# A change to a kernel

A Trainium2 kernel in raw Bass. Each change is traced through the code before it is run; then its result is given, and at the end why.

## The inputs

From the reference program:

~~~python
kernel_name = 'mk_perceiver_d2_seqx_r2_e4c3b0'
~~~

The reference program's inputs, by name, type and shape:

~~~text
x: float32 [1, 512, 512]
ctx_1024: float32 [1, 8192, 512]
mask_BxS2_bk0: bool [1, 8192]
mask_Bx1xSxS2_ik1: int32 [1, 1, 512, 8192]
L0_xattn_Wq: float32 [512, 512]
L0_xattn_bq: float32 [512]
L0_xattn_Wkv: float32 [1024, 512]
L0_xattn_bkv: float32 [1024]
L0_xattn_qn_w: float32 [32]
L0_xattn_qn_b: float32 [32]
L0_xattn_kn_w: float32 [32]
L0_xattn_kn_b: float32 [32]
L0_xattn_Wo: float32 [512, 512]
L0_xattn_bo: float32 [512]
L0_attn_w_qkv: float32 [512, 1536]
L0_attn_b_qkv: float32 [1536]
L0_attn_w_out: float32 [512, 512]
L0_attn_b_out: float32 [512]
L0_ffn_router: float32 [512, 8]
L0_ffn_W1: float32 [8, 512, 2048]
L0_ffn_W2: float32 [8, 2048, 512]
L1_xattn_Wq: float32 [512, 512]
L1_xattn_bq: float32 [512]
L1_xattn_Wk: float32 [512, 512]
L1_xattn_bk: float32 [512]
L1_xattn_Wv: float32 [512, 512]
L1_xattn_bv: float32 [512]
L1_xattn_Wo: float32 [512, 512]
L1_xattn_bo: float32 [512]
L1_attn_cantor_coords: float32 [1024]
L1_attn_Wq: float32 [512, 512]
L1_attn_Wk: float32 [512, 512]
L1_attn_Wv: float32 [512, 512]
L1_attn_Wo: float32 [512, 512]
L1_attn_bo: float32 [512]
L1_ffn_Wg: float32 [512, 8]
L1_ffn_W1: float32 [8, 512, 1024]
L1_ffn_W2: float32 [8, 1024, 512]
~~~

## The kernel

This version passes the check below. Parts that the changes do not touch are left out, as marked.

~~~python
import numpy as np
import concourse.bass as bass
from concourse import mybir
F32 = mybir.dt.float32
F32R = mybir.dt.float32r
BF16 = mybir.dt.bfloat16
I32 = mybir.dt.int32
U8 = mybir.dt.uint8
U32 = mybir.dt.uint32
ALU = mybir.AluOpType
ACT = mybir.ActivationFunctionType
AX = mybir.AxisListType
# ... lines 13 to 24 left out
class Queue:
    def __init__(self, name):
        self.name, self.items, self.stack = name, [], []
    def __call__(self, fn, tok=None, n=1):
        self.items.append(("op", fn, tok, n))
    def take(self, tok, n=1):
        assert tok.to == self.name, (tok.name, tok.to, self.name)
        self.items.append(("take", tok, n))
# ... lines 33 to 35 left out
    def give(self, tok, n=1):
        self.items.append(("give", tok, n))
# ... lines 38 to 124 left out
def build(nc, a, out, stop=99, dbg=None):
    q = {n: Queue(n) for n in ("pe", "act", "dve", "pool", "sp")}
    pe, act, dve, pool, sp = (q[n] for n in ("pe", "act", "dve", "pool", "sp"))
    toks = {}
    def T(name, to):
        if name not in toks:
            toks[name] = Tok(nc, name, to)
        assert toks[name].to == to, name
        return toks[name]
# ... lines 134 to 141 left out
    QST, KST, VT, RAW, CH, CL = 0, 32768, 65536, 73728, 81920, 90112
    PP, RR, AO, WK, WV, HL = 98304, 114688, 122880, 131072, 147456, 163840
# ... lines 144 to 165 left out
    wqh = sb("wqh", [128, 4, 512], F32R, KST)
    y0 = sb("y0", [128, 4, 512], F32, KST + 8192)
    wq0 = sb("wq0", [128, 4, 512], F32, AO)
# ... lines 169 to 171 left out
    wql = sb("wql", [128, 4, 512], F32R, AO)
    yth = sb("yth", [128, 4, 512], F32R, PP)
    ytl = sb("ytl", [128, 4, 512], F32R, PP + 8192)
# ... lines 175 to 210 left out
    load(wq0[:], a["L0_xattn_WqT"], T("ld_q", "dve"))
    load(bcol[:, 0:28], a["cols0"], T("ld_q", "dve"))
    load(bcol1[:], a["cols1"], T("ld_q", "dve"))
# ... lines 214 to 217 left out
    dve.give(T("dve_pe", "pe"))
    dve.give(T("dve_act", "act"))
    pe.take(T("dve_pe", "pe"))
# ... lines 221 to 224 left out
    def chain(fn, tok=dchain):
        dve(fn, tok)
        if tok is dchain:
            dve.take(dchain)
    class Steps:
        def __init__(self):
            self.given = self.taken = 0
        def __call__(self, fn):
            dve(fn, dchain)
# ... lines 234 to 248 left out
    def list_masks():
        neg = sm("neg", 128)
        chain(lambda e, R: e.tensor_scalar(neg[0:NT, :], keep64, 1.0, BIG, ALU.subtract, ALU.mult), T("neg", "sp"))
        dve.give(T("dve_pe", "pe"))
# ... lines 253 to 255 left out
    def list_rank():
        pe.take(T("dve_pe", "pe"))
        pe.take(fr[7])
        pe(lambda e, R: e.matmul(ps[0:NT, 7, 0:1], C["up"][0:NT, 0:NT], act64, start=True, stop=True), T("pe_dve", "dve"))
    def list_place():
# ... lines 261 to 263 left out
        chain(lambda e, R: e.tensor_scalar(o64[0:NT, :], C["iota"][0:NT, 0:NLIST], rank[0:NT, :], act64, ALU.is_equal, ALU.mult),
              T("dve_pe", "pe"))
    def list_sums():
        o64 = sm("o64", NLIST)
        pe.take(T("dve_pe", "pe"))
# ... lines 269 to 291 left out
    def load_lists(on=("pe", "act", "dve", "pool", "sp")):
        load_all("nl", lst[0:1, NLIST:NLIST + 1], 15, on)
        for n in ("pe", "act", "dve"):
            if n in on:
                q[n].load("full", lambda R: lst[0:1, NLIST + 2:NLIST + 3], 0, 1)
# ... lines 297 to 304 left out
    def split(src, hi, lo, ready, n, tok):
        split_high(src, hi, ready, n)
        split_low(src, hi, lo, tok)
    def split_high(src, hi, ready, n):
        if ready is not None:
            act.take(ready, n)
        act(lambda e, R: e.activation(hi, src, ACT.Copy), T("w_hi", "dve"))
    def split_low(src, hi, lo, tok):
        dve.take(T("w_hi", "dve"))
        dve(lambda e, R: e.tensor_tensor(lo, src, hi.bitcast(F32), ALU.subtract), tok)
    def center_weight(w, c):
        total = sm("wmean", 64)[:, 16 * c:16 * c + 16]
        v = w[:, c, :].rearrange("p (h d) -> p h d", d=HD)
        chain(lambda e, R: e.tensor_reduce(total, v, AX.X, ALU.add))
        dve(lambda e, R: e.scalar_tensor_tensor(out=v, in0=total.rearrange("p (a b) -> p a b", b=1).broadcast_to([128, 16, HD]), scalar=-1.0 / HD, in1=v,
                                                op0=ALU.mult, op1=ALU.add), T("w_c", "act"))
    class Norm:
        def __init__(self, y, yh, yl, banks):
            self.y, self.yh, self.yl, self.banks = y, yh, yl, banks
            self.st, self.mv, self.sd, self.rs = sm("ln_st", 24), sm("ln_mv", 8), sm("ln_sd", 4), sm("ln_rs", 4)
            self.m, self.r = [0] * 4, [0] * 4
        def moments(self, t, run):
            self.m[t] = run(lambda e, R: e.bn_stats(self.st[:, 6 * t:6 * t + 6], xs[:, t, :]))
        def deviation(self, t, run):
            run.need(self.m[t])
            dve(lambda e, R: e.bn_aggr(self.mv[:, 2 * t:2 * t + 2], self.st[:, 6 * t:6 * t + 6]), T("ln_v", "act"))
            act.take(T("ln_v", "act"))
            act(lambda e, R: e.activation(self.sd[:, t:t + 1], self.mv[:, 2 * t + 1:2 * t + 2], ACT.Sqrt, bias=eps5[:, 0:1]), T("ln_s", "dve"))
        def inverse(self, t, run):
            dve.take(T("ln_s", "dve"))
            self.r[t] = run(lambda e, R: e.reciprocal(self.rs[:, t:t + 1], self.sd[:, t:t + 1]))
        def normed(self, t, run):
            run.need(self.r[t])
            dve(lambda e, R: e.tensor_scalar(self.y[:, t, :], xs[:, t, :], self.mv[:, 2 * t:2 * t + 1], self.rs[:, t:t + 1], ALU.subtract, ALU.mult),
                T("ln_y", "pe"))
        def stats(self, t):
            run = Steps()
            self.moments(t, run)
            self.deviation(t, run)
        def scaled(self, t):
            run = Steps()
            self.inverse(t, run)
            self.normed(t, run)
        def turn(self, t):
            b = self.banks[t]
            pe.take(T("ln_y", "pe"))
            pe.take(fr[b])
            for c in range(4):
                pe(lambda e, R, c=c: e.transpose(ps[:, b, 128 * c:128 * c + 128], self.y[:, t, 128 * c:128 * c + 128], C["ident"]),
                   T("ln_t", "act") if c == 3 else None)
            act.take(T("ln_t", "act"))
            act(lambda e, R: e.activation(self.yh[:, :, 128 * t:128 * t + 128], ps[:, b, :].rearrange("p (c t) -> p c t", c=4), ACT.Copy),
                T("ln_rdy", "pe") if self.yl is None else T("ln_h", "dve"))
        def low(self, t):
            if self.yl is not None:
                dve.take(T("ln_h", "dve"))
                dve(lambda e, R: e.tensor_tensor(self.yl[:, :, 128 * t:128 * t + 128], ps[:, self.banks[t], :].rearrange("p (c t) -> p c t", c=4),
                                                 self.yh[:, :, 128 * t:128 * t + 128].bitcast(F32), ALU.subtract), T("ln_rdy", "pe"))
        def taken(self, t):
            pe.take(T("ln_rdy", "pe"))
            pe.give(fr[self.banks[t]])
# ... lines 366 to 374 left out
    class Heads:
        def __init__(self, wh, wl, xh, xl, bias, norm, dst, is_q, mask=False, slot=None, kept=None, more=None):
# ... lines 377 to 388 left out
        def products_of(self, g, b, low):
            if not low:
                pe.take(fr[b])
            cols = slice(128 * g, 128 * g + 128)
            ops = [(w[:, c, cols], x[c], c) for c in range(4) for w, x in (((self.wh, self.xl),) if low else ((self.wh, self.xh), (self.wl, self.xh)))]
            for i, (w, x, c) in enumerate(ops):
                pe(lambda e, R, w=w, x=x, i=i: e.matmul(ps[:, b, :], w, x, start=not low and i == 0, stop=low and i == 3, skip_group_check=True),
                   T("hp_ps", "act") if low and i == 3 else None)
# ... lines 397 to 421 left out
        def low(self, g, b):
            if not self.norm:
                s, bias = self.slot(g), self.bias[:, g:g + 1]
                dve.take(T("hp_hi", "dve"))
                chain(lambda e, R: e.scalar_tensor_tensor(out=place(s, self.more)[:, self.lo, :], in0=ps[:, b, :], scalar=bias,
                                                          in1=place(s, self.more)[:, 0, :].bitcast(F32), op0=ALU.add, op1=ALU.subtract))
                dve.give(T("hp_lo", "sp"))
                dve.give(fr[b])
# ... lines 430 to 435 left out
        def deviation(self, b, exp=True):
# ... lines 437 to 528 left out
    def split_chunk(k):
        if k == 0:
            act.take(T("ld_ctx", "act"), 16 * CHT)
        act(lambda e, R: e.activation(ch[:, k], raw[:, k], ACT.Copy), T("c_hi", "dve"))
# ... lines 533 to 549 left out
    def values_out(k, b):
        act.take(T("v_ps", "act"))
        act.take(T("vt_free", "act"))
        act(lambda e, R: e.activation(vt[:, k, :], ps[:, b, :], ACT.Copy), fr[b])
# ... lines 554 to 568 left out
    def shift_rows(g, row, done, banks=(), high=mh, low=ml):
        shift_high(g, banks, high)
        shift_low(g, row, done, high, low)
    def shift_high(g, banks=(), high=mh):
# ... lines 573 to 581 left out
        act(lambda e, R: e.activation(high[g][:], ps[0:4, 7, :], ACT.Copy, scale=-1.0), T("mx_h", "dve"))
    def shift_low(g, row, done, high=mh, low=ml):
        dve.take(T("mx_h", "dve"))
        chain(lambda e, R: e.scalar_tensor_tensor(out=low[g][:], in0=ps[0:4, 7, :], scalar=-1.0, in1=high[g][:].bitcast(F32),
# ... lines 586 to 589 left out
        for i, w in enumerate((high, low)):
# ... lines 591 to 605 left out
    def attend(before, after, mask=None, nt=CHT):
# ... lines 607 to 697 left out
                pe(lambda e, R, u=u, g=g: e.matmul(ps[:, u, :], kst[0:99, 4 * g + u, 3 * KT:4 * KT], qst[0:99, 4 * g + u, :], start=True, stop=True), T("qk", "act"))
                act.take(T("qk", "act"))
                exps(g % 2, u)
            if g:
                pe.take(fr[4 + (g - 1) % 2])
                weigh(g - 1, 3, (g - 1) % 2, True, True, None)
                sums_of(g - 1, (g - 1) % 2, T("s_ps", "dve"))
                add_out(g - 1)
        for u in range(4):
            pe.give(fr[u])
        dve.give(T("vt_free", "act"))
        for e in (pe, act, dve):
            e.end()
    def sums(g, rr=rr):
        pe.take(T("r_rdy", "pe"))
        for j in range(4):
            pe(lambda e, R, j=j: e.matmul(ps[32 * j:32 * j + 32, 6, :], C["og"][:, 32 * g:32 * g + 32], rr[:, j, :], start=False, stop=False,
                                          skip_group_check=True), T("rr_free", "dve") if j == 3 else None)
    def sums_of(g, x, tok):
        for j in range(4):
            pe(lambda e, R, j=j: e.matmul(ps[32 * j:32 * j + 32, 6, :], C["og"][:, 32 * g:32 * g + 32], pp[:, 4 * x + j, :], start=False, stop=False,
                                          skip_group_check=True), tok if j == 3 else None)
    zb = sm("zb", 128)[:].bitcast(BF16)
    zb2 = zb.rearrange("p (b n) -> p b n", b=1).broadcast_to([128, 2, 256])
    bcc = sm("bcc", 8)
    alive = nc.dram_tensor("alive_row", (1, S), F32).ap()
    xsave = nc.dram_tensor("xsave", (128, 4 * D), F32).ap()
    yrows = nc.dram_tensor("yrows", (S * 2 + 256, D), F32).ap()
    xrows = nc.dram_tensor("xrows", (S * 2 + 256, D), F32).ap()
    pool(lambda e, R: e.memset(zb, 0.0), T("zb_p", "pool"))
    for w in (rsh, rsl):
        pool(lambda e, R, w=w: e.memset(w[:].bitcast(F32), 0.0), T("zb_p", "pool"))
    pool.take(T("zb_p", "pool"), 3)
    pool.give(T("pool_dve", "dve"))
    def parts(w, h, l, ld, tok):
        pool.take(ld, 16)
        for k in range(5):
            if k < 4:
                pool(lambda e, R, k=k: e.tensor_copy(h[:, k], w[:, k]), T("ms", "pool"))
            if k:
                pool(lambda e, R, k=k - 1: e.tensor_tensor(l[:, k], w[:, k], h[:, k].bitcast(F32), ALU.subtract), T("ms", "pool") if k == 4 else None)
            if k < 4:
                pool.take(T("ms", "pool"))
        pool.take(T("ms", "pool"))
        pool.give(T(tok, "pe"))
    def center_keys(c):
        total = kmean[:, c % 2]
        v = wk0[:, c, :].rearrange("p (h d) -> p h d", d=HD)
        for w in (16, 8, 4, 2, 1):
            o = total[:, 0:256].rearrange("p (h d) -> p h d", d=16)[:, :, 0:w]
            x = v if w == 16 else total[:, 0:256].rearrange("p (h d) -> p h d", d=16)[:, :, 0:2 * w]
            pool(lambda e, R, o=o, x=x, w=w: e.tensor_tensor(o, x[:, :, 0:w], x[:, :, w:2 * w], ALU.add), T("ms", "pool"))
            pool.take(T("ms", "pool"))
        m = total[:, 0:256].rearrange("p (h d) -> p h d", d=16)[:, :, 0:1]
        pool(lambda e, R: e.tensor_scalar(m, m, -1.0 / HD, None, ALU.mult), T("ms", "pool"))
        pool.take(T("ms", "pool"))
        pool(lambda e, R: e.tensor_tensor(v, v, m.broadcast_to([128, 16, HD]), ALU.add), T("ld_w", "act"))
    def keys_high(c):
        act.take(T("ld_w", "act"))
        act(lambda e, R: e.activation(wkh[:, c], wk0[:, c], ACT.Copy), T("rx_rdy", "pool"))
    def keys_low(c):
        pool.take(T("rx_rdy", "pool"))
        pool(lambda e, R: e.tensor_tensor(wkl[:, c], wk0[:, c], wkh[:, c].bitcast(F32), ALU.subtract), T("wk_rdy", "pe"))
    def start0(norm, hq, hk):
        run = Steps()
        moments, deviation, inverse, normed = (lambda t, fn=fn: fn(t, run) for fn in (norm.moments, norm.deviation, norm.inverse, norm.normed))
        want(ACT.Sqrt)
        dve.take(T("ld_x0", "dve"), 16)
        moments(0)
        n = run(lambda e, R: e.tensor_copy(keep64, m8[:, 0:128]))
        deviation(0)
        run.need(n)
        n = run(lambda e, R: e.tensor_reduce(act64, keep64, AX.X, ALU.max))
        run.need(n)
        list_masks()
        store_masks()
        list_rank()
        dve.take(T("ld_x1", "dve"), 16)
        for fn, t in ((moments, 1), (inverse, 0), (moments, 2), (normed, 0), (deviation, 1)):
            fn(t)
# ... lines 778 to 792 stand in the diff
        load(conf[:], a["consts"][:, CB:CW].bitcast(F32), T("ld_c2", "dve"))
        for k in range(2):
            load(wr[:, 32 * k:32 * k + 32], a["L%d_router" % k], T("ld_c2", "dve"))
# ... lines 796 to 816 stand in the diff
            norm.taken(t)
        pe.take(T("dve_pe", "pe"))
        pe.take(fr[7])
        pe(lambda e, R: e.matmul(ps[:, 7, 0:8], C["blkb"], bcol[:, 0:8], start=True, stop=True), T("pe_dve", "dve"))
        dve.take(T("pe_dve", "dve"))
        chain(lambda e, R: e.tensor_tensor(bcc[:], bcol[:, 0:8], ps[:, 7, 0:8], ALU.subtract))
        dve.give(fr[7])
        dve.give(T("dve_act", "act"))
        for k in range(CHT):
            split_chunk(k)
            split_chunk_low(k)
        keys_high(1)
        keys_high(2)
        act.take(T("dve_act", "act"))
        dve.take(T("ld_c2", "dve"), 64)
        chain(lambda e, R: e.tensor_copy(conr[:], conf[:]))
        dve.take(T("pool_dve", "dve"))
        parts(wv0, wvh, wvl, T("ld_wv1", "pool"), "wv_rdy")
        for c in range(4):
            hq.products_by_row(c, (0, 1, 2, 3), T("wq_rdy", "pe"))
        chunk_taken()
        hk.products_by_row(0, KB, T("wk_rdy", "pe"))
        for g in range(4):
            hq.squares(g, g)
        act.give(T("wq_done", "sp"))
        keys_high(3)
        hq.drain(0, 0)
        hq.drain(1, 1)
        hq.deviation(0, False)
        hq.drain(2, 2)
        hq.drain(3, 3)
        act.give(T("ao_free", "pool"))
        hk.products_by_row(1, KB, T("wk_rdy", "pe"))
        hq.invert()
        for g in range(4):
            hq.scale(g, g)
        for c in range(2, 4):
            hk.products_by_row(c, KB, T("wk_rdy", "pe"))
        for g in range(4):
            hq.scaled(g, g)
            hq.part_high(g)
            if g:
                hq.part_low(g - 1)
        for g in range(4):
            hk.squares(g, KB[g])
        hq.part_low(3)
        pe.take(T("wv_rdy", "pe"))
        values(0, 0)
        hk.deviation(1, False)
        for g in range(4):
            hk.drain(g, KB[g])
        act.give(T("kst_ok", "sp"))
        hk.invert()
        values(1, 2)
        for g in range(4):
            hk.scale(g, KB[g])
        values(2, 3)
        for g in range(4):
            hk.scaled(g, KB[g])
            hk.part_high(g)
            if g:
                hk.part_low(g - 1)
# ... lines 879 to 884 stand in the diff
        hk1.products_of(0, 4, False)
    def start1(added, norm):
        def keys(g):
            if g:
                hk1.products_of(g, 4 + g, False)
            hk1.products_of(g, 4 + g, True)
        run = Steps()
        x = [0] * 4
        def whole(t):
            x[t] = added(t, run)
        def moments(t):
            run.need(x[t])
            dve.give(fr[t])
            norm.moments(t, run)
        deviation, inverse, normed = (lambda t, fn=fn: fn(t, run) for fn in (norm.deviation, norm.inverse, norm.normed))
        for fn, t in ((whole, 0), (whole, 1), (moments, 0), (whole, 2), (deviation, 0), (moments, 1), (whole, 3), (deviation, 1)):
            fn(t)
        keys(0)
        hk1.drain(0, 4)
        for fn, t in ((moments, 2), (inverse, 0), (deviation, 2), (moments, 3), (normed, 0), (inverse, 1), (deviation, 3), (normed, 1)):
            fn(t)
        hk1.low(0, 4)
        for fn, t in ((inverse, 2), (normed, 2), (inverse, 3), (normed, 3)):
            fn(t)
        dve.give(T("xs_rdy", "sp"))
        load_lists(("pe",))
        keys(1)
        keys(2)
        hk1.drain(1, 5)
        for t in range(4):
            norm.turn(t)
        hk1.drain(2, 6)
        keys(3)
        hk1.drain(3, 7)
        hk1.low(1, 5)
        for t in range(4):
            norm.low(t)
            if t == 2:
                hk1.low(2, 6)
        hk1.low(3, 7)
        for t in range(4):
            norm.taken(t)
        load_lists(("act", "dve", "pool"))
        load_mask(None)
        row_of(kst[97:99], 66, 2)
        for g in range(4):
            hk1.send(g, kc_free=False)
    KB, VB = (7, 4, 5, 6), (7, 4, 7, 5)
    def xattn(L, what):
        p = "L%d_xattn_" % L
        if L == 0:
            act.give(T("raw_free", "sp"))
            act.give(T("mk_free", "sp"))
            dve.give(T("kc_free", "act"))
            dve.give(T("pa_free", "act"), 8)
            for k in range(4):
                dve.give(T("hl%d" % k, "act"))
            dve.give(T("kq_free", "sp"), 4)
            dve.give(T("vt_free", "act"), 4)
            bias, bv = bcc, bcol[:, 8:12]
            qn, kn = (bcol[:, 12:13], bcol[:, 13:14]), (bcol[:, 14:15], bcol[:, 15:16])
        else:
            bias, bv, qn, kn = bcol1, bcol1[:, 8:12], None, None
        wh, yh = ((wqh, yth), (wqh1, yth1))[L]
        hq = Heads(wh, wql, [yh[:, c, :] for c in range(4)], [ytl[:, c, :] for c in range(4)], bias[:, 0:4], qn, qst, True, kept=rr,
                   slot=lambda g: (g + 2 * L) % 4, more=([hp[:, 0], hp[:, 1]], hp1)[L])
        hk = chunk_heads(bias[:, 4:8], kn) if L == 0 else hk1
        hk.slot, hk.more = hq.slot, hq.more
        hk.done = T("key_rdy", "pe")
        if L == 0:
            start0(what, hq, hk)
            sp.take(T("mrow", "sp"), 16)
            sp.take(T("mrow2", "sp"), 48)
            row_of(qst[96:97], 66, 1)
            sp.take(T("q1", "sp"), 16)
        else:
            start1(what, Norm(y01, yth1, ytl, (0, 1, 2, 3)))
        if L == 1:
            pe.take(T("wq_rdy", "pe"))
            for g in range(4):
                hq.project(g, g)
                hq.low(g, g)
# ... lines 967 to 1052 left out
        def before(s):
# ... lines 1054 to 1059 left out
            if kn and s == 8:
                hk.deviation(7)
# ... lines 1062 to 1065 left out
        def after(s):
            for k in keys.get(s, ()):
                if k % 2:
                    hk.low(k // 2, 7)
# ... lines 1070 to 1087 left out
        def first(s):
# ... lines 1089 to 1092 left out
            if s == 2:
# ... lines 1094 to 1098 left out
                parts(chr_, wvh, wvl, T("ld_wq_p", "pool"), "wq_rdy")
# ... lines 1100 to 1109 left out
        def rest(s):
# ... lines 1111 to 1115 left out
            if 5 <= s <= 8:
                k = s - 5
                split_low(rawf[:, k], wkh[:, k], wkl[:, k], T("wo_rdy", "pe") if k == 3 else None)
# ... lines 1119 to 1131 left out
        pe.take(T("wq_rdy", "pe"))
        sp.take(T("raw_free", "sp"))
        load(rawf, a["L%d_attn_Wk" % L], T("ld_w", "act"))
        norm = Norm(y1, yth, ytl, (1, 2, 3, 6))
# ... lines 1136 to 1157 left out
    def uniform_keys():
# ... lines 1159 to 1163 left out
        dve.give(T("dve_pe", "pe"))
        chain(lambda e, R: e.tensor_tensor(u[:], u[:], kt[:], ALU.add))
        chain(lambda e, R: e.tensor_reduce(uni[:], u[:], AX.X, ALU.min))
    def turn_keys():
        pe.take(T("dve_pe", "pe"))
# ... lines 1169 to 1181 left out
    def judge(L, residual):
# ... lines 1183 to 1186 left out
        dve.give(T("dve_pe", "pe"))
        pe.take(T("dve_pe", "pe"))
# ... lines 1189 to 1198 left out
        tell_all(lambda: inverse(0))
        load_all("bad", bad[0:1, :], 1)
    def general(L, hk, kn, residual):
# ... lines 1202 to 1217 left out
        for c in range(4):
            if L == 0:
                center_weight(rawf, c)
                act.take(T("w_c", "act"))
# ... lines 1222 to 1239 left out
        def chunk(with_values):
# ... lines 1241 to 1247 left out
            for g in range(4):
                hk.project(g, 7)
                hk.low(g, 7)
            if kn:
                hk.deviation(7)
# ... lines 1253 to 1265 left out
            if L == 1:
# ... lines 1267 to 1269 left out
                dve(lambda e, R: e.tensor_scalar(mneg[:], rawi[:], 1, -BIG, ALU.is_equal, ALU.mult), T("dve_pe", "pe"))
                pe.take(T("dve_pe", "pe"))
# ... lines 1272 to 1299 left out
        if L == 1:
# ... lines 1301 to 1309 left out
            dve.give(T("dve_pe", "pe"))
            pe.take(T("dve_pe", "pe"))
# ... lines 1312 to 1329 left out
        inverse(0)
# ... lines 1331 to 1334 left out
        split(chr_[:], wvh[:], wvl[:], T("ld_wq", "act"), 16, T("wq_rdy", "pe"))
# ... lines 1336 to 1349 left out
    def inverse(k):
        cols = slice(256 * k, 256 * k + 256)
        chain(lambda e, R: e.tensor_copy(rsh[:, cols], std[:, cols]))
        dve(lambda e, R: e.tensor_tensor(rsl[:, cols], std[:, cols], rsh[:, cols].bitcast(F32), ALU.subtract), T("hp_rs", "pe"))
    def finish(bv, woh, wol, ah, al, tt, loads, norm):
# ... lines 1355 to 1387 left out
        inverse(1)
# ... lines 1389 to 1400 left out
        for t in range(4):
# ... lines 1402 to 1413 left out
            if t > 1:
                norm.turn(t - 2)
                norm.low(t - 2)
        norm.scaled(3)
    def sattn(L, norm):
        yh, yl = ([w[:, c, :] for c in range(4)] for w in (yth, ytl))
# ... lines 1420 to 1448 left out
        def low_of(x, g):
            x.low(g, 4 if x is hq else 5)
# ... lines 1451 to 1481 left out
        norm.turn(2)
        norm.low(2)
        wk(1)
        norm.turn(3)
        norm.low(3)
# ... lines 1487 to 1560 left out
        def adds(s):
# ... lines 1562 to 1580 left out
            if s % 4 == 3:
                dve.take(T("s_ps", "dve"))
                if g == 3:
# ... lines 1584 to 1587 left out
                    inverse(0)
# ... lines 1589 to 1611 left out
        norm = Norm(y1, yt, None, (1, 2, 3, 6))
# ... lines 1613 to 1635 left out
    def route(L, norm):
# ... lines 1637 to 1652 left out
        norm.turn(2)
        parts(2)
        norm.turn(3)
# ... lines 1656 to 1674 left out
        dve(lambda e, R: e.tensor_scalar(selb, rk[:], 1.5, None, ALU.is_lt), T("dve_pe", "pe"))
        chain(lambda e, R: e.tensor_scalar(sel[:], rk[:], 1.5, None, ALU.is_lt))
        pe.take(T("dve_pe", "pe"))
# ... lines 1678 to 1696 left out
        for t in range(4):
            dve(lambda e, R, t=t: e.tensor_scalar(pick[:, t, :], C["slot"], pf[:, t:t + 1], None, ALU.is_equal), T("dve_pe", "pe") if t == 3 else dchain)
# ... lines 1699 to 1777 left out
    def moe(L, norm):
# ... lines 1779 to 1792 left out
        def copy(o, x, tok):
            if L == 0:
                dve(lambda e, R: e.tensor_copy(o, x), tok)
            else:
                act(lambda e, R: e.activation(o, x, ACT.Copy), tok)
# ... lines 1798 to 1850 left out
        def aside(on, *what):
            for n in on:
                n.begin("if", lambda R: R["i"] > NE - 2)
            for fn in what:
                fn()
            for n in on:
                n.end()
        def pick_last():
            for t in range(4):
                dve(lambda e, R, t=t: e.tensor_scalar(pick[:, t, :], C["slot"], rs("lp", 4)[:, t:t + 1], None, ALU.is_equal),
                    T("dve_pe", "pe") if t == 3 else None)
# ... lines 1862 to 1926 left out
        def turn_first():
            pe.take(T("dve_pe", "pe"))
# ... lines 1929 to 1937 left out
        def turn_first_out():
# ... lines 1939 to 1942 left out
            act(lambda e, R: e.activation(*part(1), ACT.Copy), T("first", "pe"))
# ... lines 1944 to 1977 left out
        if L == 0:
            dve.give(T("raw_free", "sp"))
            for w, h, l, n in ((wkr, wkh, wkl, "k"), (wvr, wvh, wvl, "v")):
                split_low(w[:], h[:], l[:], T("w%s_rdy" % n, "pe"))
# ... lines 1982 to 1984 left out
        if L == 0:
            load(wq0[:], a["L1_xattn_WqT"], T("ld_q1", "pool"))
            pool.take(T("ld_q1", "pool"), 16)
            for c in range(4):
                pool(lambda e, R, c=c: e.tensor_copy(wqh1[:, c], wq0[:, c]), T("ms", "pool"))
            pool.take(T("ms", "pool"), 4)
            for c in range(4):
                pool(lambda e, R, c=c: e.tensor_tensor(wql[:, c], wq0[:, c], wqh1[:, c].bitcast(F32), ALU.subtract), T("wq_rdy", "pe") if c == 3 else T("ms", "pool"))
# ... lines 1993 to 1998 left out
            scan_mask()
            dve.end()
        tree(0, len(NV) + 1, expert)
        if L == 0:
            act.begin("if", lambda R: R["i"] < NE - 2)
            fetch_mask(lambda R: nc.s_assert_within(R["i"], 0, NE - 3, skip_runtime_bounds_check_because="only in the branch i < NE - 2"))
            act.end()
        for n in ("pe", "act", "dve"):
            q[n].end()
        def second(v, row, w, prior):
            sp.load("v", v, 0, len(NV))
            sp.begin("if", lambda R: R["v"] > len(NV) - 1)
            step(row, w, prior, 256)
            sp.end()
        sp.begin("loop", NE - 1, "i")
        second(told(WIDTH), told(FIRST), lambda R: R["i"] * (2 * NU), told(PRIOR))
        step(told(FIRST, 1), lambda R: R["i"] * (2 * NU) + 2 * NU, told(PRIOR2))
        sp.end()
        last = lambda o, k=0: lambda R: li[0:1, o + NE - 1 + k:o + NE + k]
        second(last(WIDTH), last(FIRST), lambda R: (NE - 1) * 2 * NU, last(PRIOR))
        sp.take(T("xg_free", "sp"))
        take_rows(last(FIRST, 1))
        put_rows(last(PRIOR2), T("yr_rdy", "pool"))
        if L == 0:
            fold_mask()
            store_masks()
            sp.take(T("mrow", "sp"), 16)
            load_lists(("sp",))
            load_chunk(lambda R: 0)
            for u in range(2):
                sp.take(T("wf_" + UN[u], "sp"))
            sp.give(T("rr_p", "pool"))
            pool.take(T("rr_p", "pool"))
        pool.take(T("yr_rdy", "pool"), 16)
        for t in range(4):
            rows(yg0, 0, t, T("yg%d" % t, "dve"))
            rows(yg1, 1, t, T("yg%d" % t, "dve"))
        if L == 0:
            act.take(T("ms_free", "act"))
            for k in range(CHT):
                split_chunk(k)
            want(ACT.Sqrt)
        for u in range((2, 0)[L], 2 * NU):
            sp.take(T("wf_" + UN[u], "sp"))
        sp.take(T("xg_free", "sp"))
        pe.take(T("dve_pe", "pe"))
        for u in range(2):
            for t in range(4):
                pe(lambda e, R, u=u, t=t: e.transpose(ps[:, 4 + u, 128 * t:128 * t + 128], pick[:, t, 128 * u:128 * u + 128].bitcast(F32), C["ident"]),
                   T("ln_t", "act") if t == 3 else None)
            act.take(T("ln_t", "act"))
            act(lambda e, R, u=u: e.activation(pick2[:, u, :], ps[:, 4 + u, :], ACT.Copy), fr[4 + u])
        turn_out(T("ln_t", "act"))
        if L == 1:
            for t in range(2):
                gathered(t)
        for u in range(2):
            x = ps[:, 6 + u, :]
            act.take(T("ln_t", "act"))
            act(lambda e, R, u=u, x=x: e.activation(yeh[:, u, :], x, ACT.Copy), T("c_hi", "dve"))
            dve.take(T("c_hi", "dve"))
            dve(lambda e, R, u=u, x=x: e.tensor_tensor(yel[:, u, :], x, yeh[:, u, :].bitcast(F32), ALU.subtract), T("dve_pe", "pe"))
        if L == 0:
            first_keys()
        else:
            for t in range(2, 4):
                gathered(t)
        for u in range(2):
            pe.take(T("dve_pe", "pe"))
            pe.give(fr[6 + u])
            for t in range(4):
                for k, w in enumerate((yeh, yel)):
                    pe(lambda e, R, u=u, t=t, w=w, k=k: e.matmul(ps[:, t, :], pick2[:, u, 128 * t:128 * t + 128], w[:, u, :], start=u + k == 0, stop=u + k == 2,
                                                                  skip_group_check=True), T("pe_dve", "dve") if u + k == 2 else None)
        def added(t, fn=chain):
            dve.take(T("pe_dve", "dve"))
            return fn(lambda e, R: e.scalar_tensor_tensor(out=xs[:, t, :], in0=ps[:, t, :], scalar=gw[:, 4 + t:5 + t], in1=xs[:, t, :],
                                                          op0=ALU.mult, op1=ALU.add))
        if L == 0:
            return added
# ... lines 2079 to 2085 stand in the diff
        added = moe(0, norm)
    if stop == 3:
        for t in range(4):
            added(t)
            dve.give(fr[t])
    if stop > 3:
        norm = xattn(1, added)
    if stop > 4:
        norm = sattn(1, norm)
    if stop > 5:
        moe(1, norm)
    if stop < 6:
        dve.give(T("xs_rdy", "sp"), 4)
    for t in range(4):
        sp.take(T("xs_rdy", "sp"))
        sp(lambda e, R, t=t: e.dma_start(out[128 * t:128 * t + 128, :], xs[:, t, :]), T("out", "sp"), 16)
    sp.take(T("out", "sp"), 64)
    with nc.Block() as blk:
        for n, on in (("pe", blk.tensor), ("act", blk.scalar), ("dve", blk.vector), ("pool", blk.gpsimd), ("sp", blk.sync)):
            on(lambda e, n=n: q[n].run(e))
def arrange(I):
    f = {k: np.asarray(v) for k, v in I.items()}
    A = {}
    c = np.ascontiguousarray
    A["consts"] = constants()[0]
    A["x"] = c(f["x"][0].reshape(4, 128, D).transpose(1, 0, 2))
    ctx = f["ctx_1024"][0].reshape(NT, KT, 4, 128).transpose(0, 3, 2, 1).reshape(NT, 128, 4 * KT)
    A["ctxT"] = np.concatenate([ctx, np.zeros((1, 128, 4 * KT), np.float32)])
    A["mask0"] = c(f["mask_BxS2_bk0"][0].reshape(NT, KT)).view(np.int32)
    A["mrows"] = np.stack([np.full(KT, -BIG, np.float32), np.zeros(KT, np.float32), np.ones(KT, np.float32)])
    i = np.arange(S)
    often = (np.log(np.stack([np.clip(33 - i, 1, None), np.clip(i - 479, 1, None)]).astype(np.float64)) / SCALE).astype(np.float32)
    def high(w):
        m, e = np.frexp(w)
        return np.ldexp(np.rint(np.ldexp(m, 12)), e - 12).astype(np.float32)
    A["often"] = c(np.stack([high(often), high(often - high(often))], 1).reshape(4, S))
    A["ends"] = np.eye(S, dtype=np.float32)[[0, S - 1]]
    def wt(w):
        return c(w.T.reshape(4, 128, -1).transpose(1, 0, 2))
    def col(b):
        return b.reshape(-1, 128).T
    A["L0_xattn_WqT"] = wt(f["L0_xattn_Wq"])
    A["L0_xattn_WkT"] = wt(f["L0_xattn_Wkv"][:512])
    A["L0_xattn_WvT"] = wt(f["L0_xattn_Wkv"][512:])
    A["L0_xattn_WoT"] = wt(f["L0_xattn_Wo"])
    A["L0_xattn_bo"] = f["L0_xattn_bo"][None]
    bkv = f["L0_xattn_bkv"]
    w = f["L0_attn_w_qkv"].reshape(4, 128, 3, 512).transpose(2, 1, 0, 3)
    for n, m in zip("qkv", w):
        A["L0_attn_W" + n] = c(m)
    A["L0_attn_Wo"] = c(f["L0_attn_w_out"].reshape(4, 128, 512).transpose(1, 0, 2))
    A["L0_attn_bo"] = f["L0_attn_b_out"][None]
    for n in "qkvo":
        A["L1_xattn_W%sT" % n] = wt(f["L1_xattn_W" + n])
        A["L1_attn_W" + n] = wt(f["L1_attn_W" + n])
    A["L1_xattn_bo"] = f["L1_xattn_bo"][None]
    A["L1_attn_bo"] = f["L1_attn_bo"][None]
    A["cols1"] = c(np.concatenate([col(f["L1_xattn_b" + n]) for n in "qkv"], 1))
    m = f["mask_Bx1xSxS2_ik1"][0, 0]
    A["mkeys"] = c(m.T).reshape(NT, KT, S)
    m = np.concatenate([m, np.zeros((7 * 74 - S, m.shape[1]), m.dtype)])
    A["mscan"] = c(m.reshape(7, 74, NT, KT).transpose(0, 3, 1, 2)).reshape(7, KT, 74 * NT)
    for L, r in ((0, "router"), (1, "Wg")):
        p = "L%d_ffn_" % L
        A["L%d_router" % L] = c(f[p + r].reshape(4, 128, NE).transpose(1, 0, 2).reshape(128, 32))
        w1, w2 = f[p + "W1"], f[p + "W2"]
        nu = w2.shape[1] // 512
        w1 = w1.reshape(NE, 4, 128, nu, 4, 128).transpose(0, 3, 2, 4, 1, 5).reshape(NE, nu, 128, 2048)
        w2 = w2.reshape(NE, nu, 4, 128, 512).transpose(0, 1, 3, 2, 4).reshape(NE, nu, 128, 2048)
        w = np.concatenate([w1, w2], 1)
        A["L%d_W" % L] = w.reshape(NE * 2 * nu, 128, 2048)
    A["cols0"] = c(np.concatenate([col(f["L0_xattn_bq"]), col(bkv[:512]), col(bkv[512:])]
                                  + [np.tile(f["L0_xattn_" + n], 4)[:, None] for n in ("qn_w", "qn_b", "kn_w", "kn_b")]
                                  + [col(f["L0_attn_b_qkv"])], 1))
    return A
def kernel(**inputs):
    import concourse.bacc as _bacc
    from concourse.bass_utils import run_bass_kernel_spmd as _run
    nc = _bacc.Bacc("TRN2", target_bir_lowering=False, num_devices=1)
    A = arrange(inputs)
# ... lines 2166 to 2170 left out
~~~

## The check

Each version is built for the chip and then run in the instruction-level simulator with its race detector on. The run must end, and the outputs must be finite and agree with the reference within bounds. A version can fail by a data race, a semaphore race, a deadlock, NaN or inf, wrong values, a read of memory that it has not written, or a refusal by the build. The simulator fills memory that was never written with NaN and refuses most reads of bytes that still belong to an earlier tile. The race detector takes semaphore waits and drains, with what follows from them, as order. Queue order serves between TensorE's matmuls and transposes, except in the row-tile case below; on another engine it does not order a compute instruction's write after an earlier compute instruction's read, whatever the distance. It also counts as data races, when nothing orders them, two engines on one PSUM bank and 32-partition quadrant, reads included; two matmuls from different row tiles of one tiling mode into one bank and quadrant; and two Pool instructions in which different Q7 cores both read or both write the same 16 partitions, the cores being counted from each operand's start partition. A wait on an engine's compute instruction covers its earlier compute instructions. Most reads of SBUF or PSUM bytes last written under another tensor's name are refused, padding included.

## Change 1, to the kernel above

~~~diff
--- before.py
+++ after.py
@@ -778,15 +778,33 @@
         run.all()
         list_place()
         list_sums()
-        for fn, t in ((moments, 3), (deviation, 2), (inverse, 1), (normed, 1)):
+        for fn, t in ((moments, 3), (deviation, 2), (inverse, 1), (normed, 1), (deviation, 3)):
             fn(t)
+        norm.turn(0)
+        norm.turn(1)
+        inverse(2)
+        normed(2)
+        inverse(3)
+        normed(3)
+        norm.turn(2)
+        norm.turn(3)
         run.all()
+        dve.take(T("ld_q", "dve"), 48)
+        dve.give(T("dve_pe", "pe"))
+        def query_high(c):
+            center_weight(wq0, c)
+            act.take(T("w_c", "act"))
+            act(lambda e, R: e.activation(wqh[:, c], wq0[:, c], ACT.Copy), T("w_hi", "dve"))
+        def query_low(c):
+            split_low(wq0[:, c], wqh[:, c], wql[:, c], T("wq_rdy", "pe"))
+        query_high(0)
+        norm.low(0)
+        norm.low(1)
+        query_low(0)
+        norm.low(2)
+        norm.low(3)
         list_out()
-        for fn, t in ((deviation, 3), (inverse, 2), (normed, 2), (inverse, 3), (normed, 3)):
-            fn(t)
-        for t in range(4):
-            norm.turn(t)
-        load_lists()
+        load_lists(("pe", "sp"))
         load_chunk(lambda R: 0)
         load(wv0[:], a["L0_xattn_WvT"], T("ld_wv1", "pool"))
         load(con[:, CA:CB], a["consts"][:, CA:CB], T("ld_c2", "dve"))
@@ -796,21 +814,15 @@
         load(mrow[NT:NT + 3, :], a["mrows"], T("mrow2", "sp"))
         load(ends, a["ends"], T("mrow2", "sp"))
         load(often, a["often"], T("mrow2", "sp"))
-        dve.take(T("ld_q", "dve"), 48)
-        dve.give(T("dve_pe", "pe"))
         pool.take(T("ld_k", "pool"), 16)
         for c in range(5):
             if c < 4:
-                center_weight(wq0, c)
-                act.take(T("w_c", "act"))
-                act(lambda e, R, c=c: e.activation(wqh[:, c], wq0[:, c], ACT.Copy), T("w_hi", "dve"))
                 center_keys(c)
-            if c < 2:
-                norm.low(2 * c)
-                norm.low(2 * c + 1)
             if c:
-                split_low(wq0[:, c - 1], wqh[:, c - 1], wql[:, c - 1], T("wq_rdy", "pe"))
-                if c == 2:
+                if c < 4:
+                    query_high(c)
+                    query_low(c)
+                if c == 1:
                     keys_high(0)
                 keys_low(c - 1)
         for t in range(4):
@@ -879,6 +891,7 @@
                 values_out(g - 1, (0, 2, 3)[g - 1])
         hk.part_low(3)
         want(ACT.Exp)
+        load_lists(("act", "dve", "pool"))
     def first_keys():
         pe.take(T("wk_rdy", "pe"))
         pe.take(T("c_rdy", "pe"))
@@ -2079,7 +2092,7 @@
         for t in range(4):
             added(t, lambda fn: dve(fn, T("xs_rdy", "sp")))
     hk1 = chunk_heads(bcol1[:, 4:8], None)
-    norm = xattn(0, Norm(y0, yth, ytl, (4, 5, 6, 7)))
+    norm = xattn(0, Norm(y0, yth, ytl, (4, 5, 6, 3)))
     if stop > 1:
         norm = sattn(0, norm)
     if stop > 2:
~~~

### Trace

1. Hunk by hunk.
   - `start0`, first hunk: `deviation(3)`, the later `inverse`/`normed` calls and all four `norm.turn` calls move ahead of `list_out()`. `ld_q` and the `dve_pe` give move up. `query_high(0)`, `query_low(0)` and `norm.low(0..3)` are placed before `list_out()`. `load_lists()` becomes `load_lists(("pe", "sp"))`.
   - Second hunk: the `ld_q` take and `dve_pe` give leave. The loop runs `query_high(c)`/`query_low(c)` for c = 1..3, and `keys_high(0)` moves from c == 2 to c == 1.
   - Third hunk: `load_lists(("act", "dve", "pool"))` at the end of `start0`.
   - Fourth hunk: bank of tile 3 goes from 7 to 3.

2. Statistics on VectorE. The DVE order is now moments(3), bn_aggr(2), inverse(1), normed(1), bn_aggr(3), inverse(2), normed(2), inverse(3), normed(3). Does bn_aggr(3) read `st` before bn_stats(3) has landed? `deviation` begins with `run.need(self.m[t])`, and `m[3]` was set by `moments(3)`. The Trainium skill warns that the drain between Vector instructions does not make a read-after-write safe, so that semaphore take is needed, and it stays. `inverse(t)` takes one `ln_s`; ScalarE gives them in the order 0, 1, 2, 3, and the takes are in the same order. `normed(t)` calls `run.need(self.r[t])`, and `mv` is ordered through `ln_v` and `ln_s`. Closed.

3. Mixing `Steps` with `chain`. `chain` takes one `dchain`, so no Steps increment may be outstanding. `run.all()` stands before `list_place()`, and another follows `norm.turn(3)`, ahead of `query_high(0)` and its `center_weight` chain. The new DVE ops between the two go through `run` or carry other tokens (`ln_v`, `ln_y`). Closed by the second `run.all()`.

4. Names. Inside `start0`, `inverse` and `normed` are the lambdas `lambda t, fn=fn: fn(t, run)`, so `inverse(2)` is the Norm step and not `inverse(k)` of `build`. `query_high(c)` captures its parameter c, so the deferred lambda sees the right index.

5. Turns on PE and ACT. PE queue: the `list_sums` matmuls, turn 0 (bank 4), 1 (bank 5), 2 (bank 6), 3 (bank 3). Each takes `ln_y` and `fr[b]`. ACT queue: Sqrt 2, Sqrt 3, then four copies giving `ln_h`, then the `wqh[:,0]` copy giving `w_hi`. Can ACT block DVE in a cycle? DVE needs `ln_s` 3 and 4, which precede the copies on ACT. Copy 2 needs PE turn 2, which needs normed(2); that needs only Sqrt 2. Copy 3 likewise. DVE then does center_weight(0), low(0) and low(1) with `ln_h` 1 and 2, split_low(0) with `w_hi` 1, and low(2), low(3) with `ln_h` 3 and 4. `w_hi` comes after all four copies and depends on center_weight(0) alone. No cycle.

6. Bank 7 against bank 3. With tile 3 on bank 7, would turn(3) wait for `fr[7]` from `list_out`, which now stands behind `low(3)`? The new tuple `(4, 5, 6, 3)` avoids that dependence. Bank 3: the transposes write, ACT reads after `ln_t`, DVE reads after `ln_h`, `ln_rdy` goes to PE, and `taken(3)` does `pe.give(fr[3])`. `hq.products_by_row(c, (0, 1, 2, 3), ...)` comes after that on PE. Each tile has its own bank, and on it `fr[b]`, `ln_t`, `ln_h` and `ln_rdy` order the engines, so no two engines meet on one bank in flight. Bank 7: the PE's next take is before the `blkb` matmul. Previously `list_out` had to leave one credit for turn(3), which returned it by `taken(3)`; now the `blkb` take uses that credit directly. The bodies of `list_out` and of the first `fr` credits are left out. Nothing printed takes `fr[3]` earlier in `start0`.

7. Accumulation bits in bank 3. The fp32 transposes leave bits set, as other matmuls do. The printed `products_of` opens with `start=not low and i == 0`; the body of `products_by_row` is left out, but it already reuses banks after other matmuls. No suspicion remains that printed code supports.

8. Memory reuse caused by the earlier turns. `yth` is PP 98304..106496, `ytl` is 106496..114688, `wqh` is 32768..40960, `y0` is 40960..49152, and `wq0`/`wql` share 122880..131072. Can an earlier write hit a list operand still to be read by `list_out`? `neg` and `o64` are `sm` tensors under their own names, and `wmean` is another. `wqh` and `y0` do not overlap. `query_low(0)` overwrites row 0 of `wq0` in place after ACT's read, ordered by `w_hi`; `wql` rows 1 to 3 are written only when their own c comes round. The placement of `lst` is in left-out lines, but its act, dve and pool reads in `start1` already come after much other work.

9. The `dve_pe` token. DVE now gives it before `list_out`; PE takes it after `norm.taken`. Would a give inside `list_out`, or the lists' notification, swap with it? The printed list code uses `dve_pe` once for `list_masks` and once for `list_place`, taken by `list_rank` and `list_sums`, both earlier. How `list_out` tells the engines is left out, so a shared token cannot be excluded, but no printed line shows one. The same question applies to `dve_act`: the act load now follows `act.take(T("dve_act", "act"))`. If the lists' notification used that token, `bcc` could be read early. No printed line shows that either. This is residual risk, not a finding.

10. `pe_dve`. Producers in order: `list_rank`, `list_sums`, `blkb`. Consumers in DVE order: `list_place` and `list_out` (bodies left out), then the printed take before `bcc`. The moved `norm.low` calls take `ln_h`, so the order is unchanged.

11. Split list load. PE and SP load after `list_out`; ACT, DVE and Pool at the end of `start0`. Does any act, dve or pool instruction in between use "nl" or "full"? The printed ops there (`split_chunk`, `parts`, `center_keys`, `keys_low`, drains, `values_out`) use no R. The attend loops come after `start0`. `start1` also splits the load by engine, with the same argument form. SP's wait on `list_out` delays `load_chunk` and `wv0`; DVE reaches `list_out` needing only `ld_q`, whose loads stand before `start0`, so SP is not in a cycle.

12. Loop by hand.
    - c = 0: Pool center_keys(0).
    - c = 1: center_keys(1), query 1, then `keys_high(0)` on ACT after `wqh[1]`, then Pool `keys_low(0)`. ACT's `ld_w` was given by center_keys(0). Pool waits for ACT, which waits for DVE center 1 after `list_out`; DVE does not wait on Pool in the printed lines.
    - c = 2 and 3: queries 2 and 3; `keys_low(1)` and `keys_low(2)` wait for `keys_high(1)` and `keys_high(2)`, which follow the chunk splits on ACT.
    - c = 4: `keys_low(3)` only, awaiting the later `keys_high(3)`.
    
    ACT's route to `keys_high(3)` passes hq squares, which need `wq_rdy` 1 to 4 and `wk_rdy` for row 0 only, from `keys_low(0)`. PE's `wv_rdy` take is after the four key rows. No cycle. `wq_rdy` is given in the order 0, 1, 2, 3.

13. Weighing. The riskiest new access is bank 3 for tile 3. It is closed by `pe.give(fr[self.banks[t]])` after `ln_rdy`, ahead of the first query products. Next is the crossing of list notifications with `dve_pe` and `dve_act`, which rests on lines left out; no printed line turns it into a fault. The forecast is that the reordering keeps every printed token paired and the version passes.

Verdict before the run: it passes the check (chance of passing: 74 in 100).

### Result

The version passed the check.

## Why change 1 passed

A near version deadlocked:

~~~text
DeadlockException: Deadlock detected!
simulate(): machine quiescent with 5 timeline(s) still parked — deadlock:
  Core 0: PE waits for ACT, ACT waits for PE.
  The program has branches, so an instruction said to be still to come may never run.
  Core 0: PE is stuck at I-221 (EventSemaphore, just before kernel.py:353): fr7 (Sem107) is 0 and must be >= 1. ACT I-11434 (Activation, kernel.py:415) would add 1, but comes 73 instructions after I-11361, where ACT is stuck; 218 more instructions would add to it.
[cut]
~~~

From that version to this one:

~~~diff
--- before.py
+++ after.py
@@ -2093,5 +2093,5 @@
             added(t, lambda fn: dve(fn, T("xs_rdy", "sp")))
     hk1 = chunk_heads(bcol1[:, 4:8], None)
-    norm = xattn(0, Norm(y0, yth, ytl, (4, 5, 6, 7)))
+    norm = xattn(0, Norm(y0, yth, ytl, (4, 5, 6, 3)))
     if stop > 1:
         norm = sattn(0, norm)
~~~

The place most likely to break was the bank of tile 3. The change moves `norm.turn(3)` ahead of `list_out()`. `turn` does `pe.take(fr[b])` before its transposes, and `list_rank` has already done `pe.take(fr[7])`. With tile 3 on bank 7, the turn would need a second credit of `fr[7]`.

The near version shows this. PE is stuck where `fr7` is 0 and must be at least 1. ACT, which would add to it, is parked 73 instructions before the `Activation` that does so. PE waits for ACT and ACT for PE. The two versions differ only in `(4, 5, 6, 7)` against `(4, 5, 6, 3)`, so the bank tuple is what decides. The stuck take is that of `norm.turn(3)`: counted from the marks of left-out lines, kernel.py:353 is the `e.transpose` line in `turn`, and in `(4, 5, 6, 7)` only tile 3 has bank 7. ACT is likely parked at its `ln_t` take; the message as cut does not name that one.

The rule comes from the code: a take of a bank's token must not come before the give it depends on in the same chain of waits. Bank 3 removes the dependence, and `taken(3)` does `pe.give(fr[self.banks[t]])` before `hq.products_by_row(c, (0, 1, 2, 3), ...)`. In the kernel before the change, the turns stood after `list_out()`, which likely returned the credit; its body is left out.

On a chip. No chip run of this version is shown, and a pass in the simulator leaves that open.

The trace in hindsight. Step 6 decided it: it asked whether turn(3) would "wait for `fr[7]` from `list_out`" and closed it with the new tuple, which the near run confirms.

Step 2 is right that ScalarE gives `ln_s` in the order 0, 1, 2, 3: the code calls `deviation` in that order. Step 5's "`ln_s` 3 and 4" recounts correctly as well.

Two sentences are too wide, though their conclusions hold. Step 11's "needing only `ld_q`" leaves out other takes that DVE also passes before `list_out()`, among them `ld_x0`, `ld_x1`, `ln_s`, `ln_h` and `w_hi`; step 5 had followed the last three. Step 12's "DVE does not wait on Pool in the printed lines" overlooks `dve.take(T("pool_dve", "dve"))`, which stands after the loop and whose give on Pool stands before `start0`, so it closes no cycle.

Steps 6, 8 and 9 rested on left-out lines: the bodies of `list_out`, the first `fr` credits and the place of `lst`. The pass settles, for the simulator, the doubts over `dve_pe`, `dve_act` and the split list load.

To carry over. When a step that takes a bank's token is moved ahead of the code that returns that token, check that the bank it names is free at the new place, or give it another bank and follow that bank's give to its next user.
